# A change to a kernel

A Trainium2 kernel in raw Bass. Each change is traced through the code before it is run; then its result is given, and at the end why.

## The inputs

The reference program's inputs, by name, type and shape:

~~~text
x: float32 [32, 128, 128]
fside_Bx1x1024x16_0: float32 [32, 1, 128, 16]
cond_1024: float32 [32, 128]
L0_cond_W: float32 [128, 128]
L0_cond_fc_bias: float32 [128]
L0_attn_c: float32 [16, 64, 8]
L0_attn_Wq: float32 [128, 128]
L0_attn_bq: float32 [128]
L0_attn_Wk: float32 [128, 128]
L0_attn_bk: float32 [128]
L0_attn_Wv: float32 [128, 128]
L0_attn_bv: float32 [128]
L0_attn_Wo: float32 [128, 128]
L0_attn_bo: float32 [128]
L0_attn_rel_table: float32 [127, 16]
L0_cond2_W: float32 [128, 256]
L0_cond2_b: float32 [128]
L0_cond2_alpha: float32 [128]
L0_ffn_Wg: float32 [8, 128]
L0_ffn_ln_scale: float32 [8, 128]
L0_ffn_ln_bias: float32 [8, 128]
L0_ffn_W1: float32 [8, 128, 32]
L0_ffn_b1: float32 [8, 32]
L0_ffn_W2: float32 [8, 32, 128]
L0_ffn_b2: float32 [8, 128]
L1_cond_Wx: float32 [128, 512]
L1_cond_Wh: float32 [128, 512]
L1_cond_b: float32 [512]
L1_attn_omega: float32 [64, 64]
L1_attn_wq: float32 [1024, 128]
L1_attn_wk: float32 [1024, 128]
L1_attn_wv: float32 [1024, 128]
L1_attn_wo: float32 [128, 1024]
L1_attn_bo: float32 [128]
L1_cond2_Wx: float32 [128, 512]
L1_cond2_Wh: float32 [128, 512]
L1_cond2_b: float32 [512]
L1_ffn_Wr: float32 [128, 16]
L1_ffn_br: float32 [16]
L1_ffn_W1: float32 [16, 128, 128]
L1_ffn_b1: float32 [16, 128]
L1_ffn_g1: float32 [16, 128]
L1_ffn_be1: float32 [16, 128]
L1_ffn_W2: float32 [16, 128, 128]
L1_ffn_b2: float32 [16, 128]
L2_cond_Wx: float32 [128, 512]
L2_cond_Wh: float32 [128, 512]
L2_cond_b: float32 [512]
L2_attn_W_q: float32 [128, 128]
L2_attn_W_dkv: float32 [128, 32]
L2_attn_W_uk: float32 [32, 128]
L2_attn_W_uv: float32 [32, 128]
L2_attn_W_o: float32 [128, 128]
L2_attn_ln_gamma: float32 [32]
L2_attn_ln_beta: float32 [32]
L2_cond2_W_z: float32 [128, 128]
L2_cond2_U_z: float32 [128, 128]
L2_cond2_C_z: float32 [128, 128]
L2_cond2_b_z: float32 [128]
L2_cond2_W_r: float32 [128, 128]
L2_cond2_U_r: float32 [128, 128]
L2_cond2_C_r: float32 [128, 128]
L2_cond2_b_r: float32 [128]
L2_cond2_W: float32 [128, 128]
L2_cond2_U: float32 [128, 128]
L2_cond2_C: float32 [128, 128]
L2_cond2_b: float32 [128]
L2_ffn_ew: float32 [6, 3]
L2_ffn_act_w: float32 [6]
L2_ffn_We: float32 [20, 128, 128]
L2_ffn_be: float32 [20, 128]
L2_ffn_Wq: float32 [6, 128, 128]
L2_ffn_Wk: float32 [6, 128, 128]
L2_ffn_Wv: float32 [6, 128, 128]
L2_ffn_Wo: float32 [6, 128, 128]
L2_ffn_ln_g: float32 [128]
L2_ffn_ln_b: float32 [128]
L3_cond_weight: float32 [128, 128]
L3_attn_Wq: float32 [128, 128]
L3_attn_Wk: float32 [128, 128]
L3_attn_Wv: float32 [128, 128]
L3_attn_Wo: float32 [128, 128]
L3_cond2_router_W: float32 [256, 8]
L3_cond2_router_bias: float32 [8]
L3_cond2_w1: float32 [128, 256]
L3_cond2_w3: float32 [128, 256]
L3_cond2_w2: float32 [256, 128]
L3_cond2_W1e: float32 [8, 128, 128]
L3_cond2_W2e: float32 [8, 128, 128]
L3_ffn_Wp: float32 [128, 128]
L3_ffn_sim_matrix: float32 [8, 128]
L3_ffn_temperature: float32 []
L3_ffn_W1: float32 [8, 128, 512]
L3_ffn_b1: float32 [8, 512]
L3_ffn_W2: float32 [8, 512, 128]
L3_ffn_b2: float32 [8, 128]
~~~

## The kernel

This version passes the check below. Parts that the changes do not touch are left out, as marked.

~~~python
import math
from contextlib import ExitStack, contextmanager
import numpy as np
import concourse.bass as bass
from concourse import mybir
F32 = mybir.dt.float32
ALU = mybir.AluOpType
ACT = mybir.ActivationFunctionType
AX_X = mybir.AxisListType.X
P = 128
NB = 32
NTOK = NB * P
BANK = 512
CHUNK = 512
# ... lines 15 to 42 left out
        self.tile, self.at, here = tile, {}, 0
# ... lines 44 to 50 left out
class Core:
    def __init__(self, nc, ctx):
# ... lines 53 to 57 left out
        self.gates = ctx.enter_context(nc.sbuf_tensor("gates", [P, NB * 16], F32))
# ... lines 59 to 70 left out
    before = nc.snapshot_sems()
# ... lines 72 to 82 left out
def past(eng, sem, value):
    if not isinstance(value, int) or value > 0:
        eng.wait_ge(sem, value)
def tok(t, n):
    return bass.ds(t, n)
def low_rank_stage(core, dram, rel):
    nc, w, ps = core.nc, core.pack(0), core.ps
    with stage_scope(nc) as ctx:
        sb = lambda name, shape: ctx.enter_context(nc.sbuf_tensor("lr_" + name, shape, F32))
        sem = lambda name: nc.alloc_semaphore("lr_" + name)
# ... lines 93 to 140 left out
        def _(dve):
# ... lines 142 to 150 left out
            def split_bias(h):
                done = h * 4
# ... lines 153 to 181 left out
def attention_stage(core, name, steps, unroll, heads, cfg, next_load=None):
# ... lines 183 to 194 left out
    with stage_scope(nc) as ctx:
        sb = lambda n, shape: ctx.enter_context(nc.sbuf_tensor(f"{name}_{n}", shape, F32))
        sem = lambda n: nc.alloc_semaphore(f"{name}_{n}")
# ... lines 198 to 203 left out
        parts, tm, ident16 = [ctx.enter_context(nc.sbuf_tensor(f"{name}_{n}", [P, P], B16))
# ... lines 205 to 249 left out
        def _(pool):
# ... lines 251 to 261 left out
            def split_max(st):
                n = st.n
                tops, rest, none = [tile[:, :].rearrange("p (g t) -> p g t", g=4) for tile in (mt, left, nothing)]
                part = [parts[:, :].rearrange("p (g c) -> p g c", g=4)[:, :, 4 * k:4 * k + 4] for k in range(3)]
# ... lines 266 to 493 left out
        def _(dve):
# ... lines 495 to 504 left out
            def normalise(st):
# ... lines 506 to 509 left out
                sums, scale = by_tile(turned, dh, dh + 1), rs[:, :].rearrange(
# ... lines 511 to 517 left out
                else:
                    tiles = turned.rearrange("p (g b r c) -> p g b r c", g=4, b=2, r=2)[:, :, :, :, 0:dh]
                    over = rs[:, :].rearrange("p (g b r) -> p g b r", g=4, b=2).unsqueeze(4)
# ... lines 521 to 536 left out
def plain_attention(core, k, rel=None):
    w, const, ps = core.pack(k), core.const, core.ps
    with_bias = rel is not None
    def cfg(nc, ctx, s, name, qt, km, ot):
        src = ctx.enter_context(nc.sbuf_tensor(f"{name}_src", [P, 2, P], F32))
        zero = None if with_bias else ctx.enter_context(nc.sbuf_tensor(f"{name}_zero", [P, 1], F32))
        if with_bias:
            summed = ctx.enter_context(nc.sbuf_tensor(f"{name}_biased", [P, 2, BANK], F32))
# ... lines 545 to 553 left out
        def pool(pool, st):
            n, m = st.n, st.m
            past(pool, s["v_done"], n - 1)
            pool.tensor_copy(src[:, m % 2, :], core.a[:, tok(n * P, P)]).then_inc(s["source_ready"], 1)
# ... lines 558 to 601 left out
AHEAD = 4
# ... lines 603 to 618 left out
def in_group(bank, k, gates=1):
# ... lines 620 to 624 left out
class Wave:
# ... lines 626 to 631 left out
    def group(self, lag):
        return self.i + (self.c - lag) // WAVE_PERIOD
WAVE_PERIOD, WAVE_LAG, WAVE_FIRST, WAVE_LAST = 16, 32, 44, P - AHEAD
# ... lines 635 to 643 left out
def leaky_experts_lstm_stage(core, next_load):
    nc, ps, const = core.nc, core.ps, core.const
    w, v = core.pack(1), core.pack(2)
    NE, NH = 8, 256
    ALL, TURN, OUT = 4, 5, 6
    HIDDEN, ROUTED, UNITS, TURNED, OUTPUT = 4, 5, 7, 9, 10
    NEWTON = 12
    I32, B16 = mybir.dt.int32, mybir.dt.bfloat16
    FILLS = (2, 3, 2, 3)
    with stage_scope(nc) as ctx:
        sb = lambda n, shape, t=F32: ctx.enter_context(nc.sbuf_tensor(f"first_{n}", shape, t))
        sem = lambda n: nc.alloc_semaphore("first_" + n)
# ... lines 656 to 662 left out
        lg, hot, g = sb("scores", [P, NE]), sb("hot", [P, NE]), sb("gate", [P, P])
        best, first = sb("best", [P, 1]), sb("first", [P, 1])
        sq = sb("square", [P, P + 1])
        var, half_var, inv, part = (sb(n, [P, 1]) for n in ("variance", "half_variance", "inverse", "part"))
        shifted = sb("variance_shifted", [P, 1], I32)
        newton_const = sb("newton_constants", [P, 2])
        u, um = sb("units", [P, NH]), sb("units_masked", [P, NH])
# ... lines 670 to 702 left out
        def _(pool):
            pool.memset(newton_const[:, 0:1], -0.5).then_inc(s["const_ready"], 1)
            pool.memset(newton_const[:, 1:2], 1.5).then_inc(s["const_ready"], 1)
            pool.wait_ge(s["const_ready"], 2)
            def newton(tile):
                at = tile * NEWTON
                pool.wait_ge(s["guess_ready"], tile + 1)
                past(pool, s["newton"], at)
                pool.tensor_tensor(half_var[:, :], var[:, :], newton_const[:, 0:1], ALU.mult).then_inc(s["newton"], 1)
                for r in range(3):
                    pool.tensor_tensor(part[:, :], inv[:, :], inv[:, :], ALU.mult).then_inc(s["newton"], 1)
                    pool.wait_ge(s["newton"], at + (4 * r + 2))
                    pool.tensor_tensor(part[:, :], part[:, :], half_var[:, :], ALU.mult).then_inc(s["newton"], 1)
                    pool.wait_ge(s["newton"], at + (4 * r + 3))
                    pool.tensor_tensor(part[:, :], part[:, :], newton_const[:, 1:2], ALU.add).then_inc(s["newton"], 1)
                    pool.wait_ge(s["newton"], at + (4 * r + 4))
                    last = pool.tensor_tensor(inv[:, :], inv[:, :], part[:, :], ALU.mult)
                    if r < 2:
                        last.then_inc(s["newton"], 1)
                        pool.wait_ge(s["newton"], at + (4 * r + 5))
# ... lines 723 to 729 left out
        def _(pe):
# ... lines 731 to 773 left out
                past(pe, s["gt_ready"], tile)
# ... lines 775 to 777 left out
            def output(tile):
                pe.wait_ge(s["gelu_ready"], tile + 1)
                pe.wait_ge(s["gt_ready"], tile + 1)
# ... lines 781 to 825 left out
        def _(act):
# ... lines 827 to 831 left out
            def leaky_tanh(st):
                act.wait_ge(s["leaky_z_done"], st.s(1))
                act.activation(gl[:, :, :], in_group(ps[:, 2 + st.c // 4 % 2, :], st.c), ACT.Tanh, bias=half_b[:, :],
                               scale=0.5).then_inc(s["leaky_gate_ready"], 1)
            def cell_tanh(st):
                act.wait_ge(s["c_ready"], st.s(1 - FIRST_LAG))
                act.activation(tc[:, :], c2[:, :], ACT.Tanh, scale=0.5).then_inc(s["tc_ready"], 1)
            def leaky_out(st):
                act.wait_ge(s["mixed"], st.s(1))
                act.activation(ring[:, st.c % WAVE_PERIOD, :].unsqueeze(1), pre_act[:, :, :], ACT.Tanh,
                               scale=0.5).then_inc(s["leaky_ready"], 1)
            def square(tile):
                act.wait_ge(s["hidden_done"], tile + 1)
                past(act, s["summed"], tile)
                past(act, s["hot_ready"], tile)
                act.activation(sq[:, 0:P], ps[:, ALL, NE:NE + P], ACT.Square, scale=P ** -0.5).then_inc(
                    s["square_ready"], 1)
                act.activation(lg[:, :], ps[:, ALL, 0:NE], ACT.Copy).then_inc(s["scores_ready"], 1)
            def gelu(tile):
# ... lines 851 to 853 left out
                act.activation(gt[:, :], ps[:, TURN, NH:NH + P], ACT.Copy).then_inc(s["gt_ready"], 1)
# ... lines 855 to 871 left out
        def _(dve):
# ... lines 873 to 875 left out
            dve.memset(sq[:, P:P + 1], 1.0e-5).then_inc(s["set"], 1)
# ... lines 877 to 903 left out
            def prepare(st):
# ... lines 905 to 916 left out
                if st.c == 11:
# ... lines 918 to 922 left out
                    link(dve.tensor_tensor(bias_left[:, 1, :], bias_left[:, 0, :], bias_half[:, :], ALU.subtract))
# ... lines 924 to 950 left out
            def sums(tile):
                dve.wait_ge(s["square_ready"], tile + 1)
                past(dve, s["inv_ready"], tile)
                dve.tensor_reduce(var[:, :], sq[:, :], AX_X, ALU.add).then_inc(s["summed"], 1)
                dve.wait_ge(s["summed"], tile + 1)
                dve.tensor_scalar(shifted[:, :], var[:, :].bitcast(I32), 1, None,
                                  ALU.logical_shift_right).then_inc(s["shift_ready"], 1)
                dve.wait_ge(s["shift_ready"], tile + 1)
                past(dve, s["unit_ready"], tile)
                dve.tensor_scalar(inv[:, :].bitcast(I32), shifted[:, :], -1.0, float(0x5F3759DF), ALU.mult,
                                  ALU.add).then_inc(s["guess_ready"], 1)
            def route(tile):
                dve.wait_ge(s["scores_ready"], tile + 1)
                dve.tensor_reduce(best[:, :], lg[:, :], AX_X, ALU.max).then_inc(s["route"], 1)
                dve.wait_ge(s["route"], tile * 3 + 1)
                dve.scalar_tensor_tensor(out=hot[:, :], in0=lg[:, :], scalar=best[:, :], in1=const("tie8"),
                                         op0=ALU.is_equal, op1=ALU.mult).then_inc(s["route"], 1)
                dve.wait_ge(s["route"], tile * 3 + 2)
                dve.tensor_reduce(first[:, :], hot[:, :], AX_X, ALU.max).then_inc(s["route"], 1)
                dve.wait_ge(s["route"], tile * 3 + 3)
                past(dve, s["turn_done"], tile)
                dve.tensor_scalar(g[:, 0:NE], hot[:, :], first[:, :], None, ALU.is_equal).then_inc(s["hot_ready"], 1)
            def units(tile):
                dve.wait_ge(s["inv_ready"], tile + 1)
                past(dve, s["masked_ready"], tile)
                dve.scalar_tensor_tensor(out=u[:, :], in0=ps[:, ALL, NE + P:NE + P + NH], scalar=inv[:, :],
                                         in1=b1_rows[:, :], op0=ALU.mult, op1=ALU.add).then_inc(s["unit_ready"], 1)
                dve.wait_ge(s["unit_ready"], tile + 1)
                dve.wait_ge(s["hot_ready"], tile + 1)
                past(dve, s["turn_done"], tile)
                dve.tensor_tensor(um[:, :].rearrange("p (e h) -> p e h", e=NE),
                                  u[:, :].rearrange("p (e h) -> p e h", e=NE),
                                  g[:, 0:NE].unsqueeze(2).broadcast_to([P, NE, 32]), ALU.mult).then_inc(
                    s["masked_ready"], 1)
# ... lines 985 to 989 left out
            def body(st, known):
# ... lines 991 to 1000 left out
                if tile is not None:
                    sums(tile)
                    route(tile)
                tile = tile_at(st, UNITS, known)
                if tile is not None:
                    units(tile)
# ... lines 1007 to 1013 left out
def lstm_experts_lstm_stage(core, dram):
    nc, ps, const = core.nc, core.ps, core.const
    packs = [core.pack(4), core.pack(3)]
    w = core.pack(3)
    NE, NQ = 16, 4
# ... lines 1019 to 1025 stand in the diff
    B16 = mybir.dt.bfloat16
    gates = core.gate(NE)
    with stage_scope(nc) as ctx:
        sb = lambda n, shape, t=F32: ctx.enter_context(nc.sbuf_tensor(f"wave_{n}", shape, t))
        sem = lambda n: nc.alloc_semaphore("wave_" + n)
# ... lines 1031 to 1033 left out
        ring = sb("states", [P, 2, WAVE_PERIOD, NB])
# ... lines 1035 to 1044 left out
        ones = sb("ones", [P, P], B16)
        src = sb("src", [P, 4, P])
        g = sb("gate", [P, 2, P])
        lg = sb("logits", [P, NB, NE])
# ... lines 1049 to 1055 stand in the diff
        u = sb("units", [P, 2, BANK])
        ht = sb("hidden_turned", [P, 2, BANK])
        acc = sb("acc", [P, 2, 4, P])
        two = sb("sum_of_two", [P, 2, P])
        total_in = sb("sum_of_four", [P, 2, P])
        gt = sb("gates_turned", [P, 2, P])
        s = {n: sem(n) for n in [
# ... lines 1063 to 1069 stand in the diff
        block = ctx.enter_context(nc.Block())
        def item(st, lag, known):
            if known and not 0 <= st.c - lag < 4 * NB:
                return None
            return st.s(-lag), st.every4(lag), (st.c - lag) % 4
        def tile_at(st, lag, known):
            it = item(st, lag, known)
            return it[1] if it is not None and it[2] == 0 else None
        def group_at(st, part, known):
            if known and not ROUTE <= st.c - part < ROUTE + P:
                return None
            return st.group(ROUTE) if (st.c - ROUTE) % WAVE_PERIOD == part else None
# ... lines 1082 to 1094 left out
        def _(pool):
            pool.memset(newton_const[:, 0, :], -0.5).then_inc(s["const_ready"], 1)
            pool.memset(newton_const[:, 1, :], 1.5).then_inc(s["const_ready"], 1)
# ... lines 1098 to 1120 left out
            def tile_gates(tile, m, group):
                pool.wait_ge(s["gates_ready"], group + 1)
                past(pool, s["y_added"], tile * 4 - 4)
                past(pool, s["gt_done"], tile - 1)
# ... lines 1125 to 1145 stand in the diff
                past(pool, s["total_done"], tile - 1)
                pool.tensor_tensor(two[:, :, :], acc[:, m, 0:2, :], acc[:, m, 2:4, :], ALU.add).then_inc(
                    s["two_ready"], 1)
                pool.wait_ge(s["two_ready"], tile + 1)
# ... lines 1150 to 1155 stand in the diff
                        pool.wait_ge(s["h_ready"], st.s())
                        keep(st.s(-KEPT), (st.c // 4 - 1) % 4)
                it = item(st, UNIT, known)
                if it is not None:
                    newton(it[0], it[2])
                tile = tile_at(st, HSRC, known)
                if tile is not None:
                    past(pool, s["h_done"], tile * 4 - 12)
                    source(st, tile)
# ... lines 1165 to 1173 stand in the diff
            keep(P - AHEAD, 3)
        @block.tensor
        def _(pe):
# ... lines 1177 to 1184 left out
            def gates_part(st, j, half, state, name):
                lo, at = NB * (2 * half + j), st.c // 2 % 2 * 4 * HALF
                return pe.matmul(ps[lo:lo + NB, st.c % 2, at:at + 4 * HALF].rearrange(
# ... lines 1188 to 1200 left out
            def recurrent(st, known):
                past(pe, s["h_ready"], st.s())
                for half in range(2):
                    for j in running(st, known):
                        first = known and st.c == WAVE_LAG * (1 - j)
                        state = const("cond") if first else ring[:, j, (st.c - 1) % WAVE_PERIOD, :]
# ... lines 1207 to 1232 left out
            def logits(st, tile):
                past(pe, s["gelu_ready"], st.s(-TURNED))
                m = (st.c - LOGITS) // 4 % 4
                pe.matmul(ps[:, TURN, 0:NE], ring[:, 1, 4 * m:4 * m + 4, :].rearrange("p t b -> p (t b)"), w("Wr"),
                          start=True, stop=True).then_inc(s["logits_done"], 1)
            def gates_turn(st, tile):
                pe.wait_ge(s["g_ready"], tile + 1)
                past(pe, s["gelu_ready"], st.s(-TURNED))
                pe.transpose(ps[:, TURN, 0:P], g[:, (st.c - GTURN) // 4 % 2, :], const("ident")).then_inc(
                    s["gt_done"], 1)
            def total(st, tile):
                m = (st.c - TOTAL) // 4 % 2
                pe.wait_ge(s["sum_ready"], tile + 1)
                pe.wait_ge(s["gt_ready"], tile + 1)
# ... lines 1247 to 1250 left out
            def hidden(st, n, tile, q):
# ... lines 1252 to 1257 left out
                pe.matmul(ps[:, bank, :], src[:, (st.c - HID) // 4 % 4, :], w1[:, q * CHUNK:(q + 1) * CHUNK], start=False,
# ... lines 1259 to 1268 left out
            def turn(n, q, scored, turned):
                pe.wait_ge(s["unit_ready"], n + 1)
                past(pe, s["gelu_ready"], n)
                if scored is not None:
                    pe.wait_ge(s["lg_ready"], scored + 1)
                if turned is not None:
                    pe.wait_ge(s["gt_ready"], turned + 1)
# ... lines 1276 to 1279 left out
            def fill_ends(st):
                if st.c < HID:
                    past(pe, s["lg_ready"], (st.c - LOGITS - 1) // 4 + 1)
                    fill_clock(pe, core, 4, TURN)
                if st.c >= HID + 4 * NB + 2:
                    pe.wait_ge(s["unit_ready"], 4 * NB - 1)
                    fill_clock(pe, core, 4, HBANK)
            def body(st, known):
# ... lines 1288 to 1296 left out
                summed = tile_at(st, TOTAL, known)
                if summed is not None:
                    total(st, summed)
# ... lines 1300 to 1304 left out
                it = item(st, HID, known)
                if it is not None:
                    hidden(st, *it)
                it = item(st, OUTPUT, known)
                if it is not None:
                    output(it[0], it[2], summed)
                turned(st)
                it = item(st, TURNED, known)
                if it is not None:
                    turn(it[0], it[2], scored, gated)
# ... lines 1315 to 1319 left out
        def _(act):
            wait_pack(act, core, 3)
            def gelus(n, q):
                act.wait_ge(s["turn_done"], n + 1)
                past(act, s["y_done"], n - 1)
                for j in range(4):
                    e = 4 * q + j
                    last = act.activation(ht[:, q % 2, j * P:(j + 1) * P], ps[:, TURN, j * P:(j + 1) * P], ACT.Gelu,
                                          bias=w("be1", e, 1), scale=w("g1", e, 1))
                last.then_inc(s["gelu_ready"], 1)
            def square(n, q):
# ... lines 1331 to 1337 stand in the diff
                act.activation(th[:, :, :], ps[:, st.c % 2, at:at + 4 * HALF].rearrange("p (g f) -> p g f", g=4),
                               ACT.Tanh).then_inc(s["th_ready"], 1)
            def cell_tanh(st):
                act.wait_ge(s["c_ready"], st.s(1))
                act.activation(tc[:, :], c2[:, :], ACT.Tanh, scale=0.5).then_inc(s["tc_ready"], 1)
            def state(st, known):
                if st.c % 4 == 0:
                    if not known or WAVE_PERIOD <= st.c < P + WAVE_PERIOD:
                        act.wait_ge(s["source_ready"], st.every4(WAVE_PERIOD) + 1)
                    if not known or WAVE_LAG + WAVE_PERIOD <= st.c:
                        act.wait_ge(s["kept"], st.every4(WAVE_LAG + WAVE_PERIOD) + 1)
                act.wait_ge(s["turned_ready"], st.s(1))
                act.activation(ring[:, :, st.c % WAVE_PERIOD, :], ps[:, STATE, 0:2 * NB].rearrange(
                    "p (j b) -> p j b", j=2), ACT.Copy).then_inc(s["h_ready"], 1)
            def gates_kept(st, tile):
                m = (st.c - GTURN) // 4 % 2
                act.wait_ge(s["gt_done"], tile + 1)
# ... lines 1355 to 1361 stand in the diff
                if group is not None:
                    distance(group)
                it = item(st, OUTPUT, known)
                if it is not None:
                    gelus(it[0], it[2])
# ... lines 1367 to 1371 left out
                it = item(st, HID, known)
                if it is not None:
                    square(it[0], it[2])
# ... lines 1375 to 1377 left out
        def _(dve):
            def prepare(j, k):
                wait_pack(dve, core, k)
                v, done = packs[j], 0 if j == 1 else 3
# ... lines 1382 to 1385 left out
                dve.wait_ge(s["halved"], done + 3)
                at = 0 if j == 1 else 6
                split = lambda ins: ins.then_inc(s["bias_split"], 1)
                b = v("b", rows=4)
                if j == 0:
                    split(dve.tensor_tensor(b, b, w("b", rows=4), ALU.add))
                    dve.wait_ge(s["bias_split"], at)
                split(dve.tensor_copy(bias_w[0:4, j, :], b))
                dve.wait_ge(s["bias_split"], at + 1)
                split(dve.tensor_tensor(bias_left[:, 0, j, :], b, bias_w[0:4, j, :], ALU.subtract))
                dve.wait_ge(s["bias_split"], at + 2)
                split(dve.tensor_copy(bias_half[:, j, :], bias_left[:, 0, j, :]))
                dve.wait_ge(s["bias_split"], at + 3)
                split(dve.tensor_tensor(bias_left[:, 1, j, :], bias_left[:, 0, j, :], bias_half[:, j, :],
                                        ALU.subtract))
                split(dve.tensor_copy(bias_w[32:36, j, :], bias_half[:, j, :]))
                dve.wait_ge(s["bias_split"], at + 5)
                dve.tensor_copy(bias_w[64:68, j, :], bias_left[:, 1, j, :]).then_inc(s["bias_ready"], 1)
            dve.memset(bias_w[:, :, :], 0.0).then_inc(s["c_set"], 1)
# ... lines 1405 to 1411 stand in the diff
            dve.wait_ge(s["c_set"], 7)
            dve.wait_ge(s["eps_ready"], 1)
            for base in (0, 32, 64):
                dve.tensor_copy(pick[base:base + 4, :], const("gate_pick", rows=4)).then_inc(s["bias_ready"], 1)
            prepare(1, 3)
            def fold(st):
# ... lines 1418 to 1421 left out
                if st.c == 4:
# ... lines 1423 to 1427 left out
                    for part_ in range(3):
                        link(dve.tensor_copy(b1_half[:, part_, :], left[part_]))
                        if part_ < 2:
                            link(dve.tensor_tensor(left[part_ + 1], left[part_], b1_half[:, part_, :], ALU.subtract))
# ... lines 1432 to 1459 left out
                    last = dve.tensor_tensor(hb[rows, rows], tc[rows, :], og[rows, :], ALU.mult)
                last.then_inc(s["batch_ready"], 1)
            def logits(tile):
# ... lines 1463 to 1509 stand in the diff
                dve.tensor_tensor(u[:, q % 2, :].rearrange("p (e j) -> p e j", e=4),
                                  ps[:, HBANK + q % 2, :].rearrange("p (e j) -> p e j", e=4),
                                  inv[:, q % 2, :].unsqueeze(2).broadcast_to([P, 4, P]), ALU.mult).then_inc(
                    s["unit_ready"], 1)
# ... lines 1514 to 1529 left out
            def store(tile):
                dve.wait_ge(s["total_done"], tile + 1)
                xs = positions(core.x, tile * 4, AHEAD)
# ... lines 1533 to 1543 stand in the diff
                tile = tile_at(st, TOTAL, known)
# ... lines 1545 to 1560 stand in the diff
def gru_stage(core, next_load=None):
    nc, w, ps, const = core.nc, core.pack(5), core.ps, core.const
    with stage_scope(nc) as ctx:
        sb = lambda n, shape: ctx.enter_context(nc.sbuf_tensor(f"gru_{n}", shape, F32))
        sem = lambda n: nc.alloc_semaphore(f"gru_{n}")
# ... lines 1566 to 1581 left out
        def _(pe):
            wait_pack(pe, core, 5)
            for which, c_w in enumerate(("Cr", "Cz", "C")):
# ... lines 1585 to 1638 left out
        def _(dve):
# ... lines 1640 to 1645 left out
            for which, bias in enumerate(("br", "bz", "b")):
                dve.tensor_scalar(shift[:, which, :], ps[:, COND, which * NB:(which + 1) * NB], w(bias), None,
                                  ALU.add).then_inc(shift_ready, 1)
            def step(t, k):
# ... lines 1650 to 1655 left out
                dve.tensor_tensor(rest[:, :, :], state(t), zh[:, :, :], ALU.subtract).then_inc(rest_ready, 1)
# ... lines 1657 to 1662 left out
def norm_stage(core, name, k, src, dst, m, lhs, mean, eps, gamma=None, beta=None, add_to=None, prepare=None):
    nc, ps, const = core.nc, core.ps, core.const
    with stage_scope(nc) as ctx:
        sb = lambda n, shape: ctx.enter_context(nc.sbuf_tensor(f"{name}_{n}", shape, F32))
        sem = lambda n: nc.alloc_semaphore(f"{name}_{n}")
        xc = sb("centred", [m, 2, CHUNK])
        sq = sb("square", [m, 2, CHUNK])
        sd = sb("deviation", [m, 2, CHUNK])
        inv = sb("inverse", [m, 2, CHUNK])
        s = {n: sem(n) for n in ["centred_done", "centred_ready", "square_ready", "var_done", "sd_ready", "inv_ready",
# ... lines 1673 to 1681 left out
        def _(pe):
# ... lines 1683 to 1685 left out
            def centre(c, p):
                past(pe, s["centred_ready"], c - 1)
                pe.matmul(ps[0:m, p, :], lhs, src[:, tok(c * CHUNK, CHUNK)], start=True, stop=True).then_inc(
                    s["centred_done"], 1)
            def variance(c, p):
                pe.wait_ge(s["square_ready"], c + 1)
                past(pe, s["sd_ready"], c - 1)
                pe.matmul(ps[:, 2 + p, :], mean, sq[:, p, :], start=True, stop=True).then_inc(s["var_done"], 1)
# ... lines 1694 to 1719 left out
        def _(pool):
            def one(c, p):
                pool.wait_ge(s["centred_ready"], c + 1)
                past(pool, s["var_done"], c - 1)
                pool.tensor_tensor(sq[:, p, :], xc[:, p, :], xc[:, p, :], ALU.mult).then_inc(s["square_ready"], 1)
            pairs(pool, one)
        @block.vector
        def _(dve):
            def one(c, p):
                dve.wait_ge(s["sd_ready"], c + 1)
                past(dve, s["norm_ready"], c - 1)
                dve.reciprocal(inv[:, p, :], sd[:, p, :]).then_inc(s["inv_ready"], 1)
# ... lines 1732 to 1747 left out
class Chain:
    def __init__(self, dve, sem):
        self.dve, self.sem, self.n = dve, sem, 0
    def __call__(self, ins):
        self.n += 1
        ins.then_inc(self.sem, 1)
        self.dve.wait_ge(self.sem, self.n)
def pick_first_best(dve, link, values, tie, ne, best, hot, n=NB):
# ... lines 1756 to 1760 left out
def router_stage(core, name, k, src, ne, router, gate_fn, gates, extra=None, act_fn=None, pe_first=None, next_load=None):
    nc, ps = core.nc, core.ps
    with stage_scope(nc) as ctx:
        sb = lambda n, shape: ctx.enter_context(nc.sbuf_tensor(f"{name}_{n}", shape, F32))
        sem = lambda n: nc.alloc_semaphore(f"{name}_{n}")
        logits_done, own, act_done, dve_ready = map(sem, ["logits_done", "own", "act_done", "dve_ready"])
# ... lines 1767 to 1777 left out
        def _(pe):
# ... lines 1779 to 1788 left out
            last.then_inc(logits_done, 1)
# ... lines 1790 to 1799 left out
def expert_stage(core, name, k, ne, gates, hidden, out_rhs, depth, rows_of, b2=None, shared=None, finish=None,
# ... lines 1801 to 1804 left out
    with stage_scope(nc) as ctx:
        sb = lambda n, shape: ctx.enter_context(nc.sbuf_tensor(f"{name}_{n}", shape, F32))
        sem = lambda n: nc.alloc_semaphore(f"{name}_{n}")
# ... lines 1808 to 1811 left out
        s = {n: sem(n) for n in ["g_ready", "gt_done", "gt_ready", "init_done", "h_done", "h_ready", "y_done",
# ... lines 1813 to 1825 left out
        def _(pool):
            def one(c):
                past(pool, s["y_added"], c * ne)
                pool.tensor_copy(g[:, :, :], gates[:, bass.ds(c * 4, 4), :]).then_inc(s["g_ready"], 1)
# ... lines 1830 to 1833 left out
        def _(pe):
# ... lines 1835 to 1840 left out
            def one(c):
                if "pe_first" in hidden:
                    hidden["pe_first"](pe, c, bufs)
                if b2 is not None:
# ... lines 1845 to 1848 left out
                    last.then_inc(s["gt_done"], 1)
                    pe.wait_ge(s["gt_ready"], c + 1)
# ... lines 1851 to 1879 left out
        def _(act):
            wait_pack(act, core, k)
            users = [max([e for e in range(ne) if first_tile(e) <= j < first_tile(e) + depth]) for j in range(nj)]
            def one(c):
                if "act_first" in hidden:
                    hidden["act_first"](act, c, bufs)
                if b2 is not None:
                    act.wait_ge(s["gt_done"], c + 1)
                    past(act, s["init_done"], c)
                    act.activation(gt[:, :, :], ps[0:ne, 4, :].rearrange("p (t j) -> p t j", t=4),
                                   ACT.Copy).then_inc(s["gt_ready"], 1)
# ... lines 1891 to 1928 left out
    link(dve.scalar_tensor_tensor(out=work, in0=hot, scalar=-1.0e30, in1=values, op0=ALU.mult, op1=ALU.add))
    pick_first_best(dve, link, work, tie, ne, best, hot2)
    link(dve.tensor_tensor(hot, hot, hot2, ALU.add))
def layer3_gates(core):
    w = core.pack(7)
    def extra(sb, sem):
        b = dict(lg=sb("scores", [P, NB, 8]), best=sb("best", [P, NB]), work=sb("work", [P, NB, 8]),
                 hot=sb("hot", [P, NB, 8]), hot2=sb("hot2", [P, NB, 8]), low=sb("low", [P, NB]),
# ... lines 1937 to 1944 left out
    def act_fn(act, ps, logits_done, act_done, dve_ready, b):
        act.wait_ge(logits_done, 1)
        act.activation(b["lg"][:, :, :], ps[:, 0, 0:NB * 8].rearrange("p (t e) -> p t e", e=8),
                       ACT.Sigmoid).then_inc(act_done, 1)
    def gate_fn(dve, link, logits, gates, logits_done, act_done, dve_ready, b, sb):
        lg, best, work, hot, hot2, low = (b[n] for n in ("lg", "best", "work", "hot", "hot2", "low"))
# ... lines 1951 to 2008 left out
def cosine_gates(core):
    w, ps, const = core.pack(7), core.ps, core.const
    def extra(sb, sem):
        b = dict(lg=sb("scores", [P, NB, 8]), best=sb("best", [P, NB]), work=sb("work", [P, NB, 8]),
                 hot=sb("hot", [P, NB, 8]), hot2=sb("hot2", [P, NB, 8]), norm=sb("norm", [P, NB]),
                 sq=sb("square", [P, 2, CHUNK]), sn=sb("sim_unit", [8, P]), snt=sb("sim_turned", [P, 8]),
# ... lines 2015 to 2032 left out
    def act_fn(act, ps_, logits_done, act_done, dve_ready, b):
        act.wait_ge(core.loaded["p7"], 32)
        act.activation(b["ssq"][:, :], w("sim", rows=8), ACT.Square).then_inc(b["sim_sq"], 1)
# ... lines 2036 to 2045 left out
    def gate_fn(dve, link, logits, gates, logits_done, act_done, dve_ready, b, sb):
        lg, best, work, hot, hot2 = (b[n] for n in ("lg", "best", "work", "hot", "hot2"))
# ... lines 2048 to 2086 left out
def linear_attention_stage(core, next_load=None):
# ... lines 2088 to 2092 left out
    HEADS = 4
    steps = NB * NP
    with stage_scope(nc) as ctx:
        sb = lambda n, shape: ctx.enter_context(nc.sbuf_tensor(f"lin_{n}", shape, F32))
        sem = lambda n: nc.alloc_semaphore(f"lin_{n}")
        src = sb("src", [P, 2, P])
        qk = sb("qk", [P, 2, BANK])
        sq = sb("square", [P, 2, BANK])
# ... lines 2101 to 2104 left out
        inv = sb("inverse", [P, HEADS])
# ... lines 2106 to 2141 left out
        def _(pe):
# ... lines 2143 to 2181 left out
            def sums(st):
                pe.wait_ge(s["s_masked"], st.n + 1)
                pe.wait_ge(s["v_ready"], st.n + 1)
                past(pe, s["context_ready"], st.n)
                for h in range(HEADS):
                    a, half = h // 2, h % 2 if h < 2 else 3 - h
                    last = pe.matmul(ps[:, SUMS, h * (DH + 1):(h + 1) * (DH + 1)], sm[:, st.m % 2, half, a, :],
                                     vt[:, st.m % 4, h, :], start=True, stop=True)
                last.then_inc(s["sum_done"], 1)
# ... lines 2191 to 2311 left out
def latent_attention(core):
    w, const, ps = core.pack(4), core.const, core.ps
    def cfg(nc, ctx, s, name, qt, km, ot):
        sb = lambda n, shape: ctx.enter_context(nc.sbuf_tensor(f"{name}_{n}", shape, F32))
# ... lines 2316 to 2350 left out
        def dve_k(dve, st, bank, head_mask):
            n, p = st.n, st.m % 2
            both = lambda lo: ps[:, bank, lo:lo + 2 * P].rearrange("p (t j) -> p t j", t=2)
            over = lambda c: const(c).unsqueeze(1).broadcast_to([P, 2, P])
# ... lines 2355 to 2371 left out
CELLS, MAX_PREV, PAIRS = 6, 5, 4
def cell_weights_stage(core, comp, comp_bias, edge, edge_bias, turn):
    nc, w, ps = core.nc, core.pack(5), core.ps
    with stage_scope(nc) as ctx:
        sem = lambda n: nc.alloc_semaphore(f"cellw_{n}")
# ... lines 2377 to 2403 left out
def cell_attention(core, comp, comp_bias, edge, edge_bias, turn):
    w, const, ps = core.pack(5), core.const, core.ps
    def cfg(nc, ctx, s, name, qt, km, ot):
        own = ctx.enter_context(nc.sbuf_tensor(f"{name}_nodes", [P, 2, CELLS, 2 * P], F32))
        def node(pair, slot):
            if pair < 2:
                return own[:, pair, slot, :]
            at = ((pair - 2) * CELLS + slot) * (2 * P)
# ... lines 2412 to 2465 left out
        sb = lambda n, shape: ctx.enter_context(nc.sbuf_tensor("cellw_" + n, shape, F32))
# ... lines 2467 to 2473 left out
def modulated_stage(core):
    nc, w, ps, const = core.nc, core.pack(6), core.ps, core.const
    with stage_scope(nc) as ctx:
        sb = lambda n, shape: ctx.enter_context(nc.sbuf_tensor(f"mod_{n}", shape, F32))
        sem = lambda n: nc.alloc_semaphore(f"mod_{n}")
# ... lines 2479 to 2574 left out
def host_layout(i):
    f = np.float32
    part = np.arange(P)
# ... lines 2578 to 2587 left out
    inv = (1.0 / 10000.0 ** (np.arange(4, dtype=f) / 4)).astype(f)
# ... lines 2589 to 2679 left out
~~~

## The check

Each version is built for the chip and then run in the instruction-level simulator with its race detector on. The run must end, and the outputs must be finite and agree with the reference within bounds. A version can fail by a data race, a semaphore race, a deadlock, NaN or inf, wrong values, a read of memory that it has not written, or a refusal by the build. The simulator fills memory that was never written with NaN and refuses most reads of bytes that still belong to an earlier tile. The race detector takes semaphore waits and drains, with what follows from them, as order. Queue order serves between TensorE's matmuls and transposes, except in the row-tile case below; on another engine it does not order a compute instruction's write after an earlier compute instruction's read, whatever the distance. It also counts as data races, when nothing orders them, two engines on one PSUM bank and 32-partition quadrant, reads included; two matmuls from different row tiles of one tiling mode into one bank and quadrant; and two Pool instructions in which different Q7 cores both read or both write the same 16 partitions, the cores being counted from each operand's start partition. A wait on an engine's compute instruction covers its earlier compute instructions. Most reads of SBUF or PSUM bytes last written under another tensor's name are refused, padding included.

## Change 1, to the kernel above

~~~diff
--- before.py
+++ after.py
@@ -1019,7 +1019,7 @@
     HID, UNIT, TURNED, OUTPUT, SUM, TOTAL, LOGITS, GTURN, ROUTE = 18, 19, 20, 21, 22, 26, 5, 24, 18
     STATE, HBANK, TURN, OUT = 2, 4, 6, 7
     HSRC, GSRC, KEPT = 12, 20, WAVE_LAG + AHEAD
-    NEWTON, ROUTING = 12, 15
+    NEWTON, ROUTING = 11, 16
     FOLD, FOLD_BIAS = (3, 7, 4, 5), 3
     HALF = P // 2
     I32 = mybir.dt.int32
@@ -1049,7 +1049,7 @@
         m1, m2, best, dist = (sb(n, [P, 4]) for n in ("first", "second", "best", "distance"))
         hot1, hot2, work = (sb(n, [P, 4, NE]) for n in ("hot1", "hot2", "work"))
         sq = sb("square", [P, 2, 4, P + 1])
-        var, half_var, inv, part = (sb(n, [P, 2, 4]) for n in ("variance", "half_variance", "inverse", "part"))
+        half_var, inv, part = (sb(n, [P, 2, 4]) for n in ("half_variance", "inverse", "part"))
         shifted = sb("variance_shifted", [P, 2, 4], I32)
         newton_const = sb("newton_constants", [P, 2, 4])
         unit = sb("unit", [P, 1])
@@ -1063,7 +1063,7 @@
             "halved", "bias_split", "bias_ready", "z_done", "th_ready", "parts", "c_ready", "gate_ready", "tc_ready",
             "batch_ready", "turned_ready", "h_ready", "c_set", "fold_done", "folded", "split", "rows_done", "rows_ready",
             "source_ready", "x_later", "x_earlier", "kept", "g_ready",
-            "logits_done", "lg_ready", "route", "dist_ready", "dist_tanh", "gates_ready", "gt_done", "gt_ready",
+            "logits_done", "lg_ready", "route", "dist_tanh", "gates_ready", "gt_done", "gt_ready",
             "h_done", "square_ready", "summed", "eps_ready", "const_ready", "shift_ready", "guess_ready", "newton",
             "inv_ready", "unit_ready", "turn_done", "gelu_ready", "y_done", "y_added", "two_ready", "sum_ready",
             "total_done", "stored"]}
@@ -1125,21 +1125,20 @@
                 pool.tensor_copy(g[:, m, 0:NE].unsqueeze(1), gates[:, tok(tile, 1), :]).then_inc(s["g_ready"], 1)
             def newton(n, q):
                 m, at = q % 2, n * NEWTON
-                v, hv, y, z = var[:, m, :], half_var[:, m, :], inv[:, m, :], part[:, m, :]
+                hv, y, z = half_var[:, m, :], inv[:, m, :], part[:, m, :]
                 pool.wait_ge(s["guess_ready"], n + 1)
                 past(pool, s["newton"], at)
-                pool.tensor_tensor(hv, v, newton_const[:, 0, :], ALU.mult).then_inc(s["newton"], 1)
                 for r in range(3):
                     pool.tensor_tensor(z, y, y, ALU.mult).then_inc(s["newton"], 1)
+                    pool.wait_ge(s["newton"], at + (4 * r + 1))
+                    pool.tensor_tensor(z, z, hv, ALU.mult).then_inc(s["newton"], 1)
                     pool.wait_ge(s["newton"], at + (4 * r + 2))
-                    pool.tensor_tensor(z, z, hv, ALU.mult).then_inc(s["newton"], 1)
+                    pool.tensor_tensor(z, newton_const[:, 1, :], z, ALU.subtract).then_inc(s["newton"], 1)
                     pool.wait_ge(s["newton"], at + (4 * r + 3))
-                    pool.tensor_tensor(z, z, newton_const[:, 1, :], ALU.add).then_inc(s["newton"], 1)
-                    pool.wait_ge(s["newton"], at + (4 * r + 4))
                     last = pool.tensor_tensor(y, y, z, ALU.mult)
                     if r < 2:
                         last.then_inc(s["newton"], 1)
-                        pool.wait_ge(s["newton"], at + (4 * r + 5))
+                        pool.wait_ge(s["newton"], at + (4 * r + 4))
                 last.then_inc(s["inv_ready"], 1)
             def tile_sum(n, tile, m):
                 pool.wait_ge(s["y_added"], n + 1)
@@ -1150,6 +1149,9 @@
                 pool.tensor_tensor(total_in[:, m, :], two[:, 0, :], two[:, 1, :], ALU.add).then_inc(
                     s["sum_ready"], 1)
             def body(st, known):
+                it = item(st, SUM, known)
+                if it is not None and it[2] == 3:
+                    tile_sum(it[0], it[1], (st.c - SUM) // 4 % 2)
                 if st.c % 4 == 0:
                     inputs(st, known)
                     if not known or KEPT <= st.c < KEPT + P:
@@ -1165,9 +1167,6 @@
                 tile = tile_at(st, GSRC, known)
                 if tile is not None:
                     tile_gates(tile, (st.c - GSRC) // 4 % 2, st.group(GSRC))
-                it = item(st, SUM, known)
-                if it is not None and it[2] == 3:
-                    tile_sum(it[0], it[1], (st.c - SUM) // 4 % 2)
             input_quad(1, 0, 0)
             wave_loop(pool, body)
             pool.wait_ge(s["h_ready"], P + WAVE_LAG)
@@ -1331,7 +1330,7 @@
                 act.wait_ge(s["h_done"], n + 1)
                 past(act, s["summed"], n - 1)
                 act.activation(sq[:, q % 2, :, 0:P], ps[:, HBANK + q % 2, :].rearrange("p (e j) -> p e j", e=4),
-                               ACT.Square, scale=float(P) ** -0.5).then_inc(s["square_ready"], 1)
+                               ACT.Square, scale=float(2 * P) ** -0.5).then_inc(s["square_ready"], 1)
             def gate_tanh(st):
                 at = st.c // 2 % 2 * 4 * HALF
                 act.wait_ge(s["z_done"], st.s(1))
@@ -1355,7 +1354,7 @@
                 past(act, s["total_done"], tile - 1)
                 act.activation(gt[0:NE, m, :], ps[0:NE, TURN, 0:P], ACT.Copy).then_inc(s["gt_ready"], 1)
             def distance(group):
-                act.wait_ge(s["dist_ready"], group + 1)
+                act.wait_ge(s["route"], group * ROUTING + 12)
                 act.activation(dist[:, :], dist[:, :], ACT.Tanh, scale=0.5).then_inc(s["dist_tanh"], 1)
             def body(st, known):
                 group = group_at(st, 2, known)
@@ -1405,7 +1404,7 @@
             dve.memset(pick[:, :], 0.0).then_inc(s["c_set"], 1)
             dve.memset(c2[:, :], 0.0).then_inc(s["c_set"], 1)
             dve.memset(hb[:, :], 0.0).then_inc(s["c_set"], 1)
-            dve.memset(sq[:, :, :, P:P + 1], 1.0e-5).then_inc(s["eps_ready"], 1)
+            dve.memset(sq[:, :, :, P:P + 1], 0.5e-5).then_inc(s["eps_ready"], 1)
             dve.memset(ones[:, :], 1.0).then_inc(s["rows_ready"], 1)
             for tile in (b1_rows[:, :], g[:, :, :], gt[:, :, :]):
                 dve.memset(tile, 0.0).then_inc(s["c_set"], 1)
@@ -1463,47 +1462,66 @@
                 dve.wait_ge(s["logits_done"], tile + 1)
                 dve.tensor_tensor(lg[:, tok(tile, 1), :], ps[:, TURN, 0:NE].unsqueeze(1), w("br").unsqueeze(1),
                                   ALU.add).then_inc(s["lg_ready"], 1)
-            def link(ins, group, n):
-                ins.then_inc(s["route"], 1)
-                dve.wait_ge(s["route"], group * ROUTING + n)
             over = lambda t: t[:, :].unsqueeze(2).broadcast_to([P, 4, NE])
             tie = const("tie16").unsqueeze(1).broadcast_to([P, 4, NE])
-            def pick_best(values, top, hot, group, n):
-                link(dve.tensor_reduce(top[:, :], values, AX_X, ALU.max), group, n + 1)
-                link(dve.tensor_tensor(hot[:, :, :], values, over(top), ALU.is_equal), group, n + 2)
-                link(dve.tensor_tensor(hot[:, :, :], hot[:, :, :], tie, ALU.mult), group, n + 3)
-                link(dve.tensor_reduce(best[:, :], hot[:, :, :], AX_X, ALU.max), group, n + 4)
-                link(dve.tensor_tensor(hot[:, :, :], hot[:, :, :], over(best), ALU.is_equal), group, n + 5)
-            def route_first(group):
-                dve.wait_ge(s["lg_ready"], group * 4 + 4)
+            def pick_best(at, values, top, hot, routed):
+                if at == 0:
+                    routed(dve.tensor_reduce(top[:, :], values, AX_X, ALU.max))
+                if at == 1:
+                    routed(dve.tensor_tensor(hot[:, :, :], values, over(top), ALU.is_equal))
+                if at == 2:
+                    routed(dve.tensor_tensor(hot[:, :, :], hot[:, :, :], tie, ALU.mult))
+                if at == 3:
+                    routed(dve.tensor_reduce(best[:, :], hot[:, :, :], AX_X, ALU.max))
+                if at == 4:
+                    routed(dve.tensor_tensor(hot[:, :, :], hot[:, :, :], over(best), ALU.is_equal))
+            def route(st, known, at):
+                part_ = (st.c - ROUTE) % WAVE_PERIOD
+                group = group_at(st, part_, known) if part_ < 3 else None
+                if group is None:
+                    return
+                done = group * ROUTING + (6 * part_ + at)
+                if part_ or at:
+                    dve.wait_ge(s["route"], done)
+                routed = lambda ins: ins.then_inc(s["route"], 1)
                 values = lg[:, tok(group * 4, 4), :]
-                pick_best(values, m1, hot1, group, 0)
-                link(dve.scalar_tensor_tensor(out=work[:, :, :], in0=hot1[:, :, :], scalar=-1.0e30, in1=values,
-                                              op0=ALU.mult, op1=ALU.add), group, 6)
-            def route_second(group):
-                pick_best(work[:, :, :], m2, hot2, group, 6)
-                past(dve, s["gates_ready"], group)
-                dve.tensor_tensor(dist[:, :], m1[:, :], m2[:, :], ALU.subtract).then_inc(s["dist_ready"], 1)
-            def route_gates(group):
-                dve.wait_ge(s["dist_tanh"], group + 1)
-                link(dve.tensor_tensor(work[:, :, :], hot1[:, :, :], hot2[:, :, :], ALU.subtract), group, 12)
-                link(dve.tensor_tensor(hot1[:, :, :], hot1[:, :, :], hot2[:, :, :], ALU.add), group, 13)
-                link(dve.tensor_tensor(work[:, :, :], work[:, :, :], over(dist), ALU.mult), group, 14)
-                link(dve.tensor_tensor(hot1[:, :, :], hot1[:, :, :], work[:, :, :], ALU.add), group, 15)
-                dve.tensor_scalar(gates[:, tok(group * 4, 4), :], hot1[:, :, :], 0.5, None, ALU.mult).then_inc(
-                    s["gates_ready"], 1)
+                if part_ == 0:
+                    if at == 0:
+                        dve.wait_ge(s["lg_ready"], group * 4 + 4)
+                    pick_best(at, values, m1, hot1, routed)
+                    if at == 5:
+                        routed(dve.scalar_tensor_tensor(out=work[:, :, :], in0=hot1[:, :, :], scalar=-1.0e30,
+                                                        in1=values, op0=ALU.mult, op1=ALU.add))
+                if part_ == 1:
+                    pick_best(at, work[:, :, :], m2, hot2, routed)
+                    if at == 5:
+                        past(dve, s["gates_ready"], group)
+                        routed(dve.tensor_tensor(dist[:, :], m1[:, :], m2[:, :], ALU.subtract))
+                if part_ == 2:
+                    if at == 0:
+                        routed(dve.tensor_tensor(work[:, :, :], hot1[:, :, :], hot2[:, :, :], ALU.subtract))
+                    if at == 1:
+                        routed(dve.tensor_tensor(hot1[:, :, :], hot1[:, :, :], hot2[:, :, :], ALU.add))
+                    if at == 2:
+                        dve.wait_ge(s["dist_tanh"], group + 1)
+                        routed(dve.tensor_tensor(work[:, :, :], work[:, :, :], over(dist), ALU.mult))
+                    if at == 3:
+                        routed(dve.tensor_tensor(hot1[:, :, :], hot1[:, :, :], work[:, :, :], ALU.add))
+                    if at == 4:
+                        dve.tensor_scalar(gates[:, tok(group * 4, 4), :], hot1[:, :, :], 0.5, None,
+                                          ALU.mult).then_inc(s["gates_ready"], 1)
             def sums(n, q):
                 dve.wait_ge(s["square_ready"], n + 1)
                 past(dve, s["inv_ready"], n - 1)
-                dve.tensor_reduce(var[:, q % 2, :], sq[:, q % 2, :, :], AX_X, ALU.add).then_inc(s["summed"], 1)
+                dve.tensor_reduce(half_var[:, q % 2, :], sq[:, q % 2, :, :], AX_X, ALU.add).then_inc(s["summed"], 1)
             def guess(n, q):
                 dve.wait_ge(s["summed"], n + 1)
-                dve.tensor_scalar(shifted[:, q % 2, :], var[:, q % 2, :].bitcast(I32), 1, None,
+                dve.tensor_scalar(shifted[:, q % 2, :], half_var[:, q % 2, :].bitcast(I32), 1, None,
                                   ALU.logical_shift_right).then_inc(s["shift_ready"], 1)
                 dve.wait_ge(s["shift_ready"], n + 1)
                 past(dve, s["unit_ready"], n - 1)
-                dve.tensor_scalar(inv[:, q % 2, :].bitcast(I32), shifted[:, q % 2, :], -1.0, float(0x5F3759DF),
-                                  ALU.mult, ALU.add).then_inc(s["guess_ready"], 1)
+                dve.tensor_scalar(inv[:, q % 2, :].bitcast(I32), shifted[:, q % 2, :], -1.0,
+                                  float(0x5F3759DF - 0x400000), ALU.mult, ALU.add).then_inc(s["guess_ready"], 1)
             def units(n, q):
                 dve.wait_ge(s["inv_ready"], n + 1)
                 past(dve, s["turn_done"], n - 1)
@@ -1533,11 +1551,9 @@
                 dve.tensor_tensor(xs, ps[:, OUT, 0:P].rearrange("p (t b) -> p t b", t=AHEAD), xs, ALU.add).then_inc(
                     s["stored"], 1)
             def body(st, known):
-                for part_, route in enumerate((route_first, route_second, route_gates)):
-                    group = group_at(st, part_, known)
-                    if group is not None:
-                        route(group)
+                route(st, known, 0)
                 cell(st)
+                route(st, known, 1)
                 tile = tile_at(st, LOGITS, known)
                 if tile is not None:
                     logits(tile)
@@ -1545,16 +1561,22 @@
                 if tile is not None:
                     store(tile)
                 state(st)
+                route(st, known, 2)
+                it = item(st, HID, known)
+                if it is not None:
+                    sums(it[0], it[2])
+                    route(st, known, 3)
+                    guess(it[0], it[2])
+                else:
+                    route(st, known, 3)
+                it = item(st, UNIT, known)
+                if it is not None:
+                    units(it[0], it[2])
+                route(st, known, 4)
                 it = item(st, OUTPUT, known)
                 if it is not None:
                     add(st, *it)
-                it = item(st, UNIT, known)
-                if it is not None:
-                    units(it[0], it[2])
-                it = item(st, HID, known)
-                if it is not None:
-                    sums(it[0], it[2])
-                    guess(it[0], it[2])
+                route(st, known, 5)
                 if known:
                     fold(st)
             wave_loop(dve, body)
~~~

### Trace

1. The diff, hunk by hunk.
   - Constants: `NEWTON` 12 to 11, `ROUTING` 15 to 16. Both are strides of semaphore targets (`newton`, `route`).
   - Buffers: `var` is dropped; `half_var` [P, 2, 4] stays.
   - Semaphores: `dist_ready` is dropped.
   - Pool `newton`: the product with -0.5 is gone, and the add of 1.5 becomes a subtract from 1.5. The waits are renumbered.
   - Pool `body`: `tile_sum` moves from last to first.
   - ACT `square`: the scale becomes (2P)^-0.5.
   - ACT `distance`: waits `route` at `group * ROUTING + 12`.
   - DVE: the eps memset becomes 0.5e-5.
   - DVE routing: three functions become `route(st, known, at)`, touching m1, m2, hot1, hot2, work, best, dist, gates and semaphore `route`.
   - DVE `sums`/`guess`: they write and read `half_var`, with a new magic constant.
   - DVE `body`: six `route` calls are interleaved; `sums`/`guess` come before `units`, and `add` comes last.

2. Newton arithmetic. The ACT square with scale (2P)^-0.5 gives x²/(2P). The reduce over P + 1 columns adds 0.5e-5, so `half_var` = 0.5·(mean + 1e-5). The old path held -0.5·var, so z = 1.5 + y²·(-0.5·var). The new one is `tensor_tensor(z, newton_const[:, 1, :], z, ALU.subtract)`, which is 1.5 - y²·hv: the same value. For the guess, halving lowers the exponent field by one (0x800000), and the shift by 1 makes that 0x400000. The constant is lowered by 0x400000 too, so the seed equals the old one up to rounding. Values agree.

3. Newton counts. Round 0 increments to at+1, at+2, at+3, at+4; round 1 to at+8; round 2 gives at+9, at+10, at+11, and its last instruction goes to `inv_ready`. The total is 11 = `NEWTON`. The waits are at+1, 2, 3, 4, then 5, 6, 7, 8, then 9, 10, 11. Each follows its own increment. For n = 1, at = 11 and `past(newton, 11)` is met. This closes.

4. `half_var` now crosses engines. The writer is DVE `sums(n)`; the readers are DVE `guess(n)` and Pool `newton(n)`. Pool waits `guess_ready` n+1, and the guess follows `dve.wait_ge(s["summed"], n + 1)`, so the write is covered. Could `sums(n+2)` overwrite the slot while `newton(n)` reads it? `past(dve, s["inv_ready"], n - 1)` at n+2 asks for n+1, which covers items 0 to n. The DVE's own read in `guess(n)` is closed by the `shift_ready` wait. Also, `part` of slot m at item n+2 is ordered through `guess_ready`, `unit_ready` >= n+1 and `inv_ready` >= n+1. No race.

5. Removed `dist_ready`. Part 0 of a group increments `route` six times (at 0 to 4 in `pick_best`, at 5 the work update), reaching 16g+6. Part 1 increments six times, the last being the `dist` subtract, reaching 16g+12. ACT waits `group * ROUTING + 12`, so it sees `dist` written. The next group's `dist` write follows `past(dve, s["gates_ready"], group)`. The in-place tanh is read by the DVE after `dist_tanh` group+1. The data order is right. All `route` increments printed are from the DVE, in a chain of waits, so no other increment can satisfy the ACT wait.

6. Part 2 of a group, with group 0 at st.c = 20 (`ROUTE` = 18, part_ = 2). `group_at` tests 18 <= 18 < 146 and returns `st.group(ROUTE)` = 0 + (20-18)//16 = 0. The body calls `route` with at = 0, 1, 2, 3, 4, 5, all without a guard on the part. The target is `done = group * ROUTING + (6 * part_ + at)`, and `if part_ or at: dve.wait_ge(s["route"], done)` emits it before any branch on `at`.
   - at 0: waits 12, increments to 13.
   - at 1: waits 13, increments to 14.
   - at 2: waits 14 and `dist_tanh` 1, increments to 15.
   - at 3: waits 15, increments to 16.
   - at 4: waits 16; the gates `tensor_scalar` increments `gates_ready`, not `route`.
   - at 5: waits 17. No branch `at == 5` exists under `part_ == 2`, so nothing is issued there.

7. Can `route` reach 17? Increments come only through `routed`, on the DVE itself. The 17th is at = 0, part 0 of group 1, at st.c = 34, which stands after this wait in the same instruction stream. ACT only waits on `route`, and the printed Pool and PE code never touches it. Could the call be skipped? `route(st, known, 5)` in `body` stands outside any `if`, and the only early return is `group is None`, which is false at c = 20. So is the wait optional through `past`? No, it is a plain `dve.wait_ge`. The DVE stops at c = 20 with `route` = 16 against a target of 17.

8. The consequence is certain on every schedule. After that wait the DVE issues no `cell` for c = 21, so `c_ready` stays put and `cell_tanh` on ACT waits at `c_ready`. `h_ready` stops, and PE `recurrent` for c = 22 could not pass `past(pe, s["h_ready"], st.s())`. The run cannot end. For a middle group g the numbers are 16g+16 against 16g+17, so the fault is not a first-trip oddity.

9. Routing hazards on the other trips. Part 0, at 0 has no `route` wait: it writes m1, whose last reader is the `dist` subtract of the previous group, covered by the later waits in part 2. `hot1` is written at at = 1 after a wait for the at 0 increment, which covers the earlier gates instruction that read it. These would be sound.

10. Moves in the DVE body. `sums(n)` with n = item at lag 18 now precedes `units(n-1)` at lag 19. `guess(n)` asks `unit_ready` n-1, that is `units(n-2)`, issued the step before. `sums(n)` asks `inv_ready` n-1, given by `newton(n-2)`, run by Pool the step before. No cycle from the printed lines. PE `hidden` has waits in lines left out, so those are not judged.

11. The Pool move. `tile_sum` at lag 22 waits `y_added` n+1, from `add` at lag 21 a step earlier. `total_done` tile-1 concerns a tile two back. Neither depends on what Pool now issues later in that step. PE `total` at lag 26 needs `sum_ready` of item q = 3 at c = 4t+25, one step before. No cycle.

12. Weighing. The Newton rewrite, `half_var` sharing, the `dist` handoff and the reordering close on printed waits. The one fault is the trailing `wait_ge(route, 16g + 17)` in part 2, at 5, which the DVE must pass before it can issue the increment that would meet it. It is met at c = 20 whatever the schedule, before any output could be compared. The forecast is a hang of the vector queue on its own semaphore.

Verdict before the run: it deadlocks (chance of passing: 3 in 100).

### Result

The version deadlocked.

~~~text
DeadlockException: Deadlock detected!
simulate(): machine quiescent with 10 timeline(s) still parked — deadlock:
  Core 0: DVE waits for an instruction of its own.
  The program has branches, so an instruction said to be still to come may never run.
  Core 0: DVE is stuck at I-13304 (EventSemaphore, just before kernel.py:1446): wave_route (Sem137) is 16 and must be >= 17. DVE I-13688 (TensorReduce, kernel.py:1469) would add 1, but comes 270 instructions after this wait, on the same engine; 47 more instructions would add to it.
  Core 0: ACT is stuck at I-11730 (Activation, kernel.py:1341): wave_c_ready (Sem118) is 21 and must be >= 22. DVE I-13308 (TensorScalarPtr, kernel.py:1451) would add 1, but comes 3 instructions after I-13304, where DVE is stuck; 74 more instructions would add to it.
  Core 0: PL is stuck at I-6849 (EventSemaphore, just before kernel.py:1132): wave_guess_ready (Sem148) is 3 and must be >= 4. DVE I-13323 (TensorScalarPtr, kernel.py:1523) would add 1, but comes 13 instructions after I-13304, where DVE is stuck; 60 more instructions would add to it.
  Core 0: SP is stuck at I-15634 (EventSemaphore, just after kernel.py:80): barrier_Pool_Activation_PE_DVE_SP_release (Sem97) is 0 and must be >= 1. PL I-15637 (EventSemaphore, just before kernel.py:74) would add 4, but comes 1171 instructions after I-6849, where PL is stuck; 26 more instructions would add to it.
  ... the rest is left out
~~~

## Trying a fix

Steps 6 and 7 found this: the DVE line's `wave_route` 16 against 17 is group 0's part 2, `at` 5. That call issues nothing, so the repair must return before its wait. An extra increment instead would overrun `ROUTING` = 16.

~~~diff
--- before.py
+++ after.py
@@ -1479,5 +1479,5 @@
                 part_ = (st.c - ROUTE) % WAVE_PERIOD
                 group = group_at(st, part_, known) if part_ < 3 else None
-                if group is None:
+                if group is None or (part_ == 2 and at == 5):
                     return
                 done = group * ROUTING + (6 * part_ + at)
~~~

The only call with no instruction to issue now leaves early, so every remaining `route` target has its increment earlier in the DVE queue: 6, 6 and 4 make 16. Part 0 of the next group writes `hot1` only after waiting for an instruction later than the gates write, so no order is lost. The hang may have hidden a fault in the reordered `units` and `add`, whose left-out waits cannot be read, but the printed waits close. Chance of passing: 87 in 100.

The patched version passed the check.

The pass confirms that the hang is gone and that no fault behind it shows in the simulator; the patched version was not run on a chip. The patch cures the fault: the call it skips issued nothing but that wait, so no order and no part of the change is lost. The forecast left the waits of `units` and `add` open as left out. That is wrong for `units`, whose waits on `inv_ready` and `turn_done` stand in the diff; those of `add` are not printed. The pass covers both in the simulator, without testing any hunk alone.

## Why change 1 failed

The deciding rule comes from the code: an engine that runs its queue in order cannot meet a wait from its own later increment.

Before the change, `link` put each increment directly in front of the wait for it, so no wait was emitted without an instruction to meet it. The Trainium skill's page on debugging hangs names unsatisfiable semaphore waits as a cause, so a chip would hang too (not run).

The trace in hindsight. The forecast before the first run was right, and steps 6 and 7 decided it. Step 8's consequence matches the message: `cell` has run for st.c 0 to 20, so `c_ready` is 21 and ACT needs 22.

Recounted, these hold: Newton's 4 + 4 + 3 = 11, the `inv_ready` target n + 1 at item n + 2, and the lags in steps 10 and 11.

The pass of the patched version supports steps 2 to 5 and 9 to 11 in the simulator only. Step 10 left the PE waits in unprinted lines open, and says so.

To carry over. When one engine's own chain of dependent instructions is cut into numbered slots with a wait computed from the slot number, count the increments in each part and check that every slot that emits a wait has an earlier increment to meet it, above all an empty slot at the end.
